# Shorter score look-ahead with filler matmuls in the last turn, earlier expert-row loads, and a reworked Pool phase for slot clearing, scatter and output bias

A Trainium2 kernel in raw Bass, reviewed for correctness before it was run.

## The reference

~~~python
import numpy as np
import jax
import jax.numpy as jnp
def _softmax(x, axis=-1):
    return jax.nn.softmax(x, axis=axis)
def _gelu(x):
    return jax.nn.gelu(x, approximate=True)
def _silu(x):
    return jax.nn.silu(x)
def _sigmoid(x):
    return jax.nn.sigmoid(x)
def _layernorm(x, axis=-1, eps=1e-05):
    m = jnp.mean(x, axis=axis, keepdims=True)
    v = jnp.var(x, axis=axis, keepdims=True)
    return (x - m) / jnp.sqrt(v + eps)
def _scatter_add(tgt, idx, src, axis=0):
    return tgt.at[idx].add(src)
def _segment_sum(src, seg, n):
    return jax.ops.segment_sum(src, seg, n)
kernel_name = 'mk_prb_d1_jaxref_r8_ab6775'
def setup_inputs(seed: int=0):
    np.random.seed(seed)
    _w = jnp.asarray
    def _L0_attn_setup():
        import jax, jax.numpy as jnp
        import numpy as np
        NUM_HEADS = 16
        PAD_ID = 0.0
        key = jax.random.key(seed)
        ks = jax.random.split(key, 9)
        B, T, C = (2, 256, 128)
        x = jax.random.normal(ks[0], (B, T, C), dtype=jnp.float32)
        lim = (6.0 / (C + C)) ** 0.5
        def w(k):
            return jax.random.uniform(k, (C, C), dtype=jnp.float32, minval=-lim, maxval=lim)
        def b(k):
            return jax.random.uniform(k, (C,), dtype=jnp.float32)
        return {'x': x, 'wq_w': w(ks[1]), 'wq_b': b(ks[2]), 'wk_w': w(ks[3]), 'wk_b': b(ks[4]), 'wv_w': w(ks[5]), 'wv_b': b(ks[6]), 'wo_w': w(ks[7]), 'wo_b': b(ks[8])}
    _L0_attn_in = _L0_attn_setup()
    def _L0_ffn_setup():
        import jax, jax.numpy as jnp
        import numpy as np
        N_EXP = 8
        TOP_K = 2
        CAPACITY_FACTOR = 1.25
        key = jax.random.key(seed)
        ks = jax.random.split(key, 5)
        B, T, D = (4, 128, 128)
        H = 4 * D
        E = N_EXP
        x = jax.random.normal(ks[0], (B, T, D), jnp.float32)
        gate_w = jax.random.normal(ks[1], (D, E), jnp.float32) * 0.02
        c_fc = jax.random.normal(ks[2], (E, D, H), jnp.float32) * 0.02
        fc_bias = jnp.zeros((E, 1, H), jnp.float32)
        c_proj = jax.random.normal(ks[3], (E, H, D), jnp.float32) * 0.02
        proj_bias = jnp.zeros((E, 1, D), jnp.float32)
        return dict(x=x, gate_w=gate_w, c_fc=c_fc, fc_bias=fc_bias, c_proj=c_proj, proj_bias=proj_bias)
    _L0_ffn_in = _L0_ffn_setup()
    _d = {'L0_attn_x': _L0_attn_in['x'], 'L0_attn_wq_w': _L0_attn_in['wq_w'], 'L0_attn_wq_b': _L0_attn_in['wq_b'], 'L0_attn_wk_w': _L0_attn_in['wk_w'], 'L0_attn_wk_b': _L0_attn_in['wk_b'], 'L0_attn_wv_w': _L0_attn_in['wv_w'], 'L0_attn_wv_b': _L0_attn_in['wv_b'], 'L0_attn_wo_w': _L0_attn_in['wo_w'], 'L0_attn_wo_b': _L0_attn_in['wo_b'], 'L0_ffn_gate_w': _L0_ffn_in['gate_w'], 'L0_ffn_c_fc': _L0_ffn_in['c_fc'], 'L0_ffn_fc_bias': _L0_ffn_in['fc_bias'], 'L0_ffn_c_proj': _L0_ffn_in['c_proj'], 'L0_ffn_proj_bias': _L0_ffn_in['proj_bias']}
    _x0 = _d['L0_attn_x']
    _d['L0_attn_x'] = jax.random.normal(jax.random.fold_in(jax.random.key(seed), 1), (8, 512, 128), dtype=_x0.dtype)
    del _x0
    return _d
def reference(L0_attn_x, L0_attn_wq_w, L0_attn_wq_b, L0_attn_wk_w, L0_attn_wk_b, L0_attn_wv_w, L0_attn_wv_b, L0_attn_wo_w, L0_attn_wo_b, L0_ffn_gate_w, L0_ffn_c_fc, L0_ffn_fc_bias, L0_ffn_c_proj, L0_ffn_proj_bias):
    def _L0_attn_ref(x, wq_w, wq_b, wk_w, wk_b, wv_w, wv_b, wo_w, wo_b):
        import jax, jax.numpy as jnp
        import numpy as np
        NUM_HEADS = 16
        PAD_ID = 0.0
        B, T, C = x.shape
        H = NUM_HEADS
        Dh = C // H
        scale = Dh ** (-0.5)
        q = (x @ wq_w.T + wq_b).reshape(B, T, H, Dh)
        k = (x @ wk_w.T + wk_b).reshape(B, T, H, Dh)
        v = (x @ wv_w.T + wv_b).reshape(B, T, H, Dh)
        scores = jnp.einsum('bthd,bshd->bhts', q, k) * scale
        key_mask = (x[:, :, 0] != PAD_ID)[:, None, None, :]
        scores = jnp.where(key_mask, scores, -jnp.inf)
        attn = jax.nn.softmax(scores, axis=-1)
        out = jnp.einsum('bhts,bshd->bthd', attn, v).reshape(B, T, C)
        return out @ wo_w.T + wo_b
    def _L0_ffn_ref(x, gate_w, c_fc, fc_bias, c_proj, proj_bias):
        import jax, jax.numpy as jnp
        import numpy as np
        N_EXP = 8
        TOP_K = 2
        CAPACITY_FACTOR = 1.25
        B, T, D = x.shape
        n = B * T
        E, k = (N_EXP, TOP_K)
        cap = int(CAPACITY_FACTOR * n * k / E)
        xt = x.reshape(n, D)
        logits = xt @ gate_w
        top_logits, top_idx = jax.lax.top_k(logits, k)
        masked = jnp.full_like(logits, -jnp.inf)
        masked = masked.at[jnp.arange(n)[:, None], top_idx].set(top_logits)
        router_probs = jax.nn.softmax(masked, axis=-1)
        exp_mask = jax.nn.one_hot(top_idx, E, dtype=jnp.int32)
        exp_mask = jnp.transpose(exp_mask, (1, 0, 2))
        exp_rank = jnp.cumsum(exp_mask.reshape(k * n, E), axis=0) - 1
        exp_rank = exp_rank.reshape(k, n, E)
        exp_mask = exp_mask * (exp_rank < cap).astype(jnp.int32)
        used_capacity = jnp.sum(exp_mask, axis=(0, 1))
        exp_rank = jnp.sum(exp_mask * exp_rank, axis=-1)
        exp_weights = exp_mask.astype(x.dtype) * router_probs[None]
        rank_oh = jax.nn.one_hot(exp_rank, cap, dtype=x.dtype)
        cb_weight = jnp.einsum('kne,knc->nec', exp_weights, rank_oh)
        sec_mask = (cb_weight != 0).astype(x.dtype)
        exp_batches = jnp.einsum('nec,nd->ecd', sec_mask, xt)
        h = jnp.einsum('ecd,edh->ech', exp_batches, c_fc) + fc_bias
        h = jax.nn.gelu(h, approximate=False)
        exp_out = jnp.einsum('ech,ehd->ecd', h, c_proj) + proj_bias
        out = jnp.einsum('nec,ecd->nd', cb_weight, exp_out)
        return out.reshape(B, T, D)
    x = L0_attn_x
    xn = _layernorm(x, axis=-1)
    x = x + _L0_attn_ref(xn, L0_attn_wq_w, L0_attn_wq_b, L0_attn_wk_w, L0_attn_wk_b, L0_attn_wv_w, L0_attn_wv_b, L0_attn_wo_w, L0_attn_wo_b) + _L0_ffn_ref(xn, L0_ffn_gate_w, L0_ffn_c_fc, L0_ffn_fc_bias, L0_ffn_c_proj, L0_ffn_proj_bias)
    return x
_drawn_inputs = setup_inputs
def setup_inputs(seed=0):
    import zlib
    import numpy as np
    out = dict(_drawn_inputs(seed))
    spreads = {'L0_ffn_fc_bias': (0.0, 0.625), 'L0_ffn_proj_bias': (0.0, 0.1)}
    factors = {'L0_attn_wk_b': 8.0}
    for name, (base, spread) in spreads.items():
        noise = np.random.default_rng([zlib.crc32(name.encode()), seed]).standard_normal(out[name].shape)
        drawn = base * np.exp(spread * noise) if base else spread * noise
        out[name] = jnp.asarray(drawn.astype(out[name].dtype))
    for name, factor in factors.items():
        out[name] = (out[name] * factor).astype(out[name].dtype)
    return out
~~~

## The kernel before

This version passed the check below.

Parts that the change does not touch are left out, as marked.

~~~python
from contextlib import ExitStack
import concourse.bass as bass
from concourse import mybir
from concourse.alu_op_type import AluOpType as ALU
F32 = mybir.dt.float32
F32R = mybir.dt.float32r
I32 = mybir.dt.int32
ACT = mybir.ActivationFunctionType
AX = mybir.AxisListType
P = 128
B, T, C = 8, 512, 128
H, DH = 16, 8
E, TOPK = 8, 2
HID = 4 * C
N = B * T
CAP = int(1.25 * N * TOPK / E)
SLOTS = E * CAP
NT = N // P
TT = T // P
HC = HID // P
ST = CAP // P
SCALE = float(DH) ** -0.5
EPS = 1e-5
MASKED = -float(2 ** 100)
UH = 8
UNITS = H // UH
GROUPS = 2 * TT
GB = UNITS * GROUPS
LEAD = 8
HALVES = 2 * UNITS
QUAD = 4
STRIP = P // QUAD
ROW_MASK = 3 * DH
ROW_MAX = ROW_MASK + 1
NR_MAX, NR_EXP = ROW_MASK + 1, ROW_MASK + 3
HI, LO = (1, 0), (0, 1)
BIGSLOT = 4.0 * SLOTS
CH = [(0, 512), (512, 512), (1024, 256)]
NCH = len(CH)
KN = TOPK * NT
EXPERTS_AFTER = 3
COMBINED_BY_POOL = 4
N_CONST, N_LATER = 8, 3
WR_DMAS, LOAD_DMAS, MAX_DMAS = 4, 8, 4
ZERO_DMAS = 10
D_FIRST = (LEAD + 4) * 2
D_TURN = GB * 2 + 3
D_EXPERTS_FROM = D_FIRST + EXPERTS_AFTER * D_TURN + D_TURN
GROUPS_BEFORE = (EXPERTS_AFTER + 1) * GB + 4
def put_after(i):
    return 4 + i * (GROUPS_BEFORE - 16) // KN
def got_after(i):
    return GROUPS_BEFORE + 1 + i * (B * GB - GROUPS_BEFORE - 4) // KN
COMBINED_AT = {GROUPS_BEFORE + 9 + 7 * b: b for b in range(COMBINED_BY_POOL, B - 1)}
class Count:
    def __init__(self, since=0):
        self.count, self.since = 0, since
    def step(self, k=1):
        self.count += k
        self.since += k
    def value(self, k=0):
        return self.count + k
def x_filled(b, g):
    n = b * GB + g
    experts_before = E * HC * NCH if n >= GROUPS_BEFORE else 0
    attn_turned = (n - 2) // GB if n >= 2 else 0
    return 1 + 4 * (n + 1) + (n + 3) // 4 + attn_turned + experts_before
def maxima_taken(m):
    return x_filled(0, 4 * (m - 1)) + 1 if m else 1
BETWEEN = [("rows", 0), ("rows", 1), ("results", 0), ("rows", 2), ("results", 1), ("results", 2)]
D_EXPERT = len(BETWEEN)
def rows_item(e, c):
    return D_EXPERTS_FROM + (NCH + (e - 1) * D_EXPERT + BETWEEN.index(("rows", c)) if e else c)
def results_end(e):
    return D_EXPERTS_FROM + NCH + (e + 1) * D_EXPERT - (NCH if e == E - 1 else 0)
def build(nc, x, wq, wk, wv, gate, wo, bq, bk, bv, bo, c_fc, fcb, c_proj, pjb, ident_d, prefix_d, keys_d, tail_d, out):
    with ExitStack() as ctx:
        def sb(name, shape, dt=F32):
            return ctx.enter_context(nc.sbuf_tensor(name, shape, dt))
        def ps(name, shape=(P, 512)):
            return ctx.enter_context(nc.psum_tensor(name, list(shape), F32))
        def sem(name):
            return ctx.enter_context(nc.semaphore(name))
        q_rows = nc.dram_tensor("q_rows", [B, H, ROW_MASK, T], F32, kind="Internal").ap()
        k_rows = nc.dram_tensor("k_rows", [B, H, ROW_MAX, T], F32, kind="Internal").ap()
        slot_x = nc.dram_tensor("slot_x", [SLOTS, C], F32, kind="Internal").ap()
        slot_y = nc.dram_tensor("slot_y", [SLOTS, C], F32, kind="Internal").ap()
# ... lines 88 to 100 left out
        K = [sb(f"K{u}", [P, 2, T], F32R) for u in range(UNITS)]
        Q = [sb(f"Q{u}", [P, 2, T], F32R) for u in range(UNITS)]
# ... lines 103 to 205 left out
        slot_y_v = slot_y.rearrange("(e s p) c -> e p s c", s=ST, p=P)
        def rows(t, b, k=0, n=TT):
            return t[:, bass.ds(b * TT + k, n), :]
        def wait(eng, s, value):
            if value > 0:
                eng.wait_ge(s, value)
# ... lines 212 to 222 left out
        def _(sp):
            def load_x(b):
                sp.dma_start(rows(acc, b), rows(x_v, b)).then_inc(s_xin[b], 16)
            load_x(0)
            sp.dma_start(ident[:], ident_d).then_inc(s_ident, 16)
# ... lines 228 to 231 left out
            sp.dma_start(wvg_s[:, C:C + E], gate).then_inc(s_const, 16)
            sp.dma_start(bv_s[:], bv.to_broadcast([P, C])).then_inc(s_const, 16)
            sp.dma_start(bo_s[:], bo.to_broadcast([P, C])).then_inc(s_const, 16)
            for b in range(2, B):
                load_x(b)
# ... lines 237 to 264 left out
                write_stacks(b, b % 2)
            load_quad(0, 0, 1)
            for b in range(6, B):
                write_stacks(b, b % 2)
                load_quad(0, 1, b % 2)
            for q in range(2):
                max_rows(0, q, q)
            def load_rows(e):
                sp.dma_start(xe[:], slot_x_v[e]).then_inc(s_xe, 16)
            def load_expert(e):
                q = e % 2
                sp.dma_start(wfc[q][:], c_fc[e]).then_inc(s_w[q], 16)
                sp.dma_start(wpj[q][:], c_pj_v[e]).then_inc(s_w[q], 16)
                sp.dma_start(fcb_s[q][:], fcb[e]).then_inc(s_w[q], 16)
                sp.dma_start(pjb_s[q][:], pjb[e].to_broadcast([P, C])).then_inc(s_w[q], 16)
            def experts():
                sp.wait_ge(s_put, KN * 16)
                load_rows(0)
                for e in range(E):
                    if e < E - 1:
                        sp.wait_ge(s_dd, rows_item(e, NCH - 1) + 1)
                        load_rows(e + 1)
                    sp.wait_ge(s_dd, results_end(e))
                    sp.dma_start(slot_y_v[e], ye[:]).then_inc(s_slot, 16)
                    if e + 2 < E:
                        load_expert(e + 2)
            c_pj_v = c_proj.rearrange("e (h p) c -> e p h c", p=P)
            def turn(b, with_experts, last):
                m = b * HALVES + 2
                if b == B - 2:
                    sp.wait_ge(s_x, x_filled(b, 3))
                    take_pool(0, 2)
                if last:
                    max_rows(1, 0, m)
                    max_rows(1, 1, m + 1)
                    take_pool(2, COMBINED_BY_POOL)
                    return
                sp.wait_ge(s_x, x_filled(b, 3))
                load_quad(b + 1, 0, 0)
                max_rows(1, 0, m)
# ... lines 305 to 318 left out
            def put_out(b):
                sp.dma_start(rows(out_v, b), rows(acc, b)).then_inc(s_out, 16)
            def take_pool(start, stop):
                for b in range(start, stop):
# ... lines 323 to 325 left out
            for b in range(COMBINED_BY_POOL, B):
                sp.wait_ge(s_comb, b + 1 - COMBINED_BY_POOL)
                put_out(b)
            sp.wait_ge(s_out, B * 16)
        @block.gpsimd
        def _(pool):
            for tile in (*Q, *K):
                nc.gpsimd.memset(tile[:].bitcast(F32), 1.0).then_inc(s_ones, 1)
            pool.wait_ge(s_const, N_CONST * 16)
            pool.wait_ge(s_later, N_LATER * 16)
            nc.gpsimd.memset(ones_r[:].bitcast(F32), 1.0)
            nc.gpsimd.tensor_copy(prefix_r[:], prefix[:]).then_inc(s_prefix, 1)
            def front(b, q):
                pool.wait_ge(s_xn, b + 1)
                pool.wait_ge(s_xT, b + 1)
                wait(pool, s_wm[q], b // 2 * 16)
                if b > 0:
                    add_bv(b - 1)
                nc.gpsimd.tensor_scalar(mrow[q][:], xT[q][0:1, :], 0.0, MASKED, ALU.is_equal, ALU.mult).then_inc(s_mask, 1)
                pool.wait_ge(s_mask, b + 1)
                pool.dma_start(k_rows[bass.ds(b, 1), :, ROW_MASK, :], mrow[q][:, None, :].bitcast(F32).to_broadcast([1, H, T])
                               ).then_inc(s_wm[q], 16)
            def add_bv(b):
                pool.wait_ge(s_ve, b * 2 + 2)
                nc.gpsimd.tensor_tensor(rows(v_all, b), rows(v_all, b), bv_s[:, None, :].to_broadcast([P, TT, C]), ALU.add)
            each_batch(front)
            add_bv(B - 1)
            for n in range(2):
                nc.gpsimd.memset(v_aug[n][:], 0.0).then_inc(s_fill, 1)
                pool.wait_ge(s_fill, 1 + 3 * n)
                for q in range(2):
                    va = v_aug[n][:].rearrange("p j (u r) c -> p (j u) r c", u=UNITS)
                    nc.gpsimd.memset(va[:, :, 4 * q:4 * q + 4, 16 + q], 1.0).then_inc(s_fill, 1)
            steps = [0]
            def link(ins):
                ins.then_inc(s_slots, 1)
                steps[0] += 1
                pool.wait_ge(s_slots, steps[0])
            pool.wait_ge(s_ranks, 1)
            pool.wait_ge(s_scan, 1)
            flat = [t.rearrange("p n e -> p (n e)") for t in (scan[:], total[:], rank[:], hot[:].bitcast(F32))]
            link(nc.gpsimd.tensor_tensor(flat[0], flat[0], flat[1], ALU.subtract))
            link(nc.gpsimd.tensor_tensor(flat[2], flat[0], flat[2], ALU.add))
            nc.gpsimd.tensor_tensor(scan[:], hot[:].bitcast(F32), keys[:, None, E:2 * E].to_broadcast([P, KN, E]), ALU.mult)
            link(nc.gpsimd.tensor_tensor(flat[2], flat[2], flat[3], ALU.mult))
            for half in (4, 2, 1):
                nc.gpsimd.tensor_tensor(rank[:, :, 0:half], rank[:, :, 0:half], rank[:, :, half:2 * half], ALU.add)
                link(nc.gpsimd.tensor_tensor(scan[:, :, 0:half], scan[:, :, 0:half], scan[:, :, half:2 * half], ALU.add))
            r_at, r_base = rank[:, :, 0], scan[:, :, 0]
            link(nc.gpsimd.tensor_scalar(keep[:], r_at, float(CAP), None, ALU.is_lt))
            link(nc.gpsimd.tensor_tensor(slot_f[:], r_at, keep[:], ALU.mult))
            link(nc.gpsimd.tensor_tensor(slot_f[:], slot_f[:], r_base, ALU.add))
            nc.gpsimd.tensor_copy(get_i[:], slot_f[:])
            link(nc.gpsimd.tensor_scalar(put_f[:], keep[:], -BIGSLOT, BIGSLOT, ALU.mult, ALU.add))
            link(nc.gpsimd.tensor_tensor(put_f[:], put_f[:], slot_f[:], ALU.add))
            pool.wait_ge(s_prob, 1)
            nc.gpsimd.tensor_tensor(wgt[:], prob[:], keep[:], ALU.mult)
            link(nc.gpsimd.tensor_copy(put_i[:], put_f[:]))
            for b in range(B):
                pool.wait_ge(s_wr[b], WR_DMAS * 16)
            per = SLOTS * C // P // ZERO_DMAS
            nc.gpsimd.memset(hid_f[:, 0:per], 0.0).then_inc(s_fill, 1)
            pool.wait_ge(s_xn, B)
            nc.gpsimd.tensor_tensor(acc[:], acc[:], bo_s[:, None, :].to_broadcast([P, NT, C]), ALU.add).then_inc(s_bo, 1)
            pool.wait_ge(s_fill, 7)
            for h in range(ZERO_DMAS):
                pool.dma_start(slot_x.rearrange("(p h r) c -> h p (r c)", p=P, h=ZERO_DMAS)[h], hid_f[:, 0:per]
                               ).then_inc(s_zero, 16)
                pool.wait_ge(s_zero, h * 16 + 16)
            for k in range(TOPK):
                for n in range(NT):
                    col = k * NT + n
                    pool.wait_ge(s_pv, put_after(col))
                    pool.indirect_dma_start(slot_x, bass.IndirectOffsetOnAxis(ap=put_i[:, col:col + 1], axis=0),
                                            xn_all[:, n, :], None, bounds_check=SLOTS - 1, oob_is_err=False
                                            ).then_inc(s_put, 16)
            for e in range(E):
                q = e % 2
                pool.wait_ge(s_w[q], e // 2 * 64 + 64)
                wide = "p (h c) -> p h c"
                nc.gpsimd.tensor_tensor(wfc_parts[q][0][:].rearrange(wide, c=P), wfc[q][:].rearrange(wide, c=P),
                                        ones[:, None, :].to_broadcast([P, HC, P]), ALU.mult).then_inc(s_split, 1)
                pool.wait_ge(s_split, e * 2 + 1)
                nc.gpsimd.tensor_tensor(wfc_parts[q][1][:], wfc[q][:], wfc_parts[q][0][:].bitcast(F32), ALU.subtract
                                        ).then_inc(s_split, 1)
            def combine(b):
                pool.wait_ge(s_get[b], TOPK * TT * 16)
                got = xn_all[:, b * TOPK * TT:(b + 1) * TOPK * TT, :].rearrange("p (k n) c -> p k n c", k=TOPK)
                weights = wgt[:].rearrange("p (k n) -> p k n", k=TOPK)[:, :, b * TT:(b + 1) * TT]
                for k in range(TOPK):
                    last = nc.gpsimd.tensor_tensor(got[:, k], got[:, k],
                                                   weights[:, k, :, None].to_broadcast([P, TT, C]), ALU.mult)
                link(last)
                link(nc.gpsimd.tensor_tensor(rows(acc, b), rows(acc, b), got[:, 0], ALU.add))
                nc.gpsimd.tensor_tensor(rows(acc, b), rows(acc, b), got[:, 1], ALU.add).then_inc(s_comb_p, 1)
            pool.wait_ge(s_slot, E * 16 + 16)
            for b in range(B):
                for k in range(TOPK):
                    for n in range(TT):
                        col = k * NT + b * TT + n
                        pool.wait_ge(s_pv, got_after((b * TOPK + k) * TT + n))
                        pool.indirect_dma_start(gathered(b, k * TT + n), None, slot_y,
                                                bass.IndirectOffsetOnAxis(ap=get_i[:, col:col + 1], axis=0),
                                                bounds_check=SLOTS - 1, oob_is_err=False).then_inc(s_get[b], 16)
                        if 0 < b <= COMBINED_BY_POOL and (k, n) == (0, 2):
                            combine(b - 1)
        @block.scalar
        def _(act):
# ... lines 434 to 440 left out
            def values(b):
                for h in range(2):
                    act.wait_ge(s_vg, b * 2 + h + 1)
                    pv = bD[h][:, 0, 0:2 * (C + E)].rearrange("p (n c) -> p n c", n=2)
                    nc.scalar.copy(rows(v_all, b, 2 * h, 2), pv[:, :, 0:C])
                    nc.scalar.copy(rows(logit, b, 2 * h, 2), pv[:, :, C:C + E]).then_inc(s_ve, 1)
            def front(b, q):
                act.wait_ge(s_var, b + 1)
# ... lines 449 to 454 left out
                act.wait_ge(s_tp, b + 1)
                wait(act, s_vg, (b - 1) * 2)
                wait(act, s_mask, b - 1)
                nc.scalar.copy(xT[q], bX[q][:]).then_inc(s_xT, 1)
            each_batch(front)
# ... lines 460 to 473 left out
            def maxima(m, q):
                wait(act, s_nq[q], m // 2 * (MAX_DMAS * 16))
                taken(nc.scalar.copy(nmT[q][:], next_x()[0:8, :]))
            def group(b, g, last=False, first=False):
# ... lines 478 to 486 left out
                for i in range(QUAD):
                    if i == 0:
                        wait(act, s_pv, n - 1)
                    if i == 3 and g == 2 and not first:
                        take_attnT()
# ... lines 492 to 494 left out
            def fill_v(b):
                wait(act, s_pv, (b - 1) * GB)
                if b == 0:
                    act.wait_ge(s_fill, 6)
# ... lines 499 to 534 left out
        def _(dve):
            chain = [0]
            def link(ins):
                ins.then_inc(s_chain, 1)
                chain[0] += 1
                dve.wait_ge(s_chain, chain[0])
            F = 2
            def moments(b, q):
                dve.wait_ge(s_xin[b], 16)
                for k in range(TT):
                    last = nc.vector.bn_stats(stats[q][:, k, :], rows(acc, b, k, 1).rearrange("p n c -> p (n c)"))
                last.then_inc(s_chain, 1)
                dve.wait_ge(s_chain, b * F + 1 if b == 0 else b * F)
                for k in range(TT):
                    last = nc.vector.bn_aggr(mv[q][:, k, :], stats[q][:, k, :])
                last.then_inc(s_var, 1)
            def norm(b, q):
                dve.wait_ge(s_std, b + 1)
                nc.vector.reciprocal(rstd[q][:], std[q][:]).then_inc(s_chain, 1)
                dve.wait_ge(s_chain, (b + 1) * F if b == B - 1 else (b + 1) * F + 1)
                for k in range(TT):
                    last = nc.vector.tensor_scalar(rows(xn_all, b, k, 1).rearrange("p n c -> p (n c)"),
                                                   rows(acc, b, k, 1).rearrange("p n c -> p (n c)"),
                                                   mv[q][:, k, 0:1], rstd[q][:, k:k + 1], ALU.subtract, ALU.mult)
                last.then_inc(s_xn, 1)
            def late(b, q):
                for w, bias in ((0, bq_s), (1, bk_s)):
                    dve.wait_ge(s_hi, b * 2 + w + 1)
                    nc.vector.scalar_tensor_tensor(out=parts[w, q][:, LO[w], :].bitcast(F32R), in0=bQK[w][:], scalar=bias[:],
                                                   in1=parts[w, q][:, HI[w], :], op0=ALU.add, op1=ALU.subtract).then_inc(s_lo, 1)
            def front(b, q):
                if b < B - 1:
# ... lines 567 to 575 left out
            chain[0] = B * F
            dve.wait_ge(s_later, N_LATER * 16)
            lg = logit[:]
            hot_k = hot[:].rearrange("p (k n) e -> p k n e", k=TOPK)
            wide = [P, NT, E]
            dve.wait_ge(s_ve, 2 * B)
            for k in range(TOPK):
                link(nc.vector.tensor_reduce(top[:, k, :], lg, AX.X, ALU.max))
# ... lines 584 to 597 left out
            def chained(ins):
                ins.then_inc(s_chain, 1)
                own.step()
                dve.wait_ge(s_chain, own.value())
            def bank():
                return bD[d.value() % 2]
            def take():
                dve.wait_ge(s_d, d.value(1))
            def scores_max(s):
                q, k = (s // TT) % 2, s % TT
                for pair in range(2):
                    take()
                    nc.vector.tensor_reduce(nmax[q][:, k, 2 * pair:2 * pair + 2], bank()[:], AX.X, ALU.max, negate=True
                                            ).then_inc(s_dd, 1)
                    d.step()
                if k == TT - 1:
                    dve.wait_ge(s_dd, d.value())
                    chained(nc.vector.tensor_copy(nmhl[q][:, :, :, 0], nmax[q][:]))
                    nc.vector.tensor_tensor(nmhl[q][:, :, :, 1], nmax[q][:], nmhl[q][:, :, :, 0].bitcast(F32), ALU.subtract
                                            ).then_inc(s_nm, 1)
            def normalise(u):
                take()
                src = bank()[:, 0, :].rearrange("p (k c) -> p k c", c=P)
                sums = bank()[:, 0, :].rearrange("p (kg c) -> p kg c", c=32)[:, :, 2 * DH:2 * DH + 2]
                chained(nc.vector.reciprocal(rsum[:].rearrange("p k g q -> p (k g) q"), sums))
                for q in range(2):
                    o = attn[:, :, u * 64 + q * 32:u * 64 + (q + 1) * 32].rearrange("p k (g c) -> p k g c", c=DH)
                    i0 = src.rearrange("p k (g c) -> p k g c", c=32)[:, :, :, DH * q:DH * (q + 1)]
                    last = nc.vector.tensor_tensor(o, i0, rsum[:, :, :, q:q + 1].to_broadcast([P, TT, 4, DH]), ALU.mult)
                last.then_inc(s_dd, 1)
                d.step()
            def take_out(b):
                dve.wait_ge(s_bo, 1)
                take()
                nc.vector.tensor_tensor(rows(acc, b), bank()[:, 0, :].rearrange("p (k c) -> p k c", c=C), rows(acc, b), ALU.add
                                        ).then_inc(s_dd, 1)
                d.step()
            def experts():
                def rows_in(e, c):
                    c0, w = CH[c]
                    dve.wait_ge(s_xhi, e * NCH + c + 1)
                    nc.vector.tensor_tensor(xeT[1][:, c0:c0 + w], bank()[:, 0, 0:w], xeT[0][:, c0:c0 + w].bitcast(F32),
                                        ALU.subtract).then_inc(s_dd, 1)
                    d.step()
                def results(e, c):
                    if c == 0:
                        dve.wait_ge(s_slot, e * 16 + 16)
                    take()
                    c0, w = CH[c]
                    k0, nk = c0 // P, w // P
                    nc.vector.tensor_tensor(ye[:, k0:k0 + nk, :], bank()[:, 0, 0:w].rearrange("p (k c) -> p k c", c=C),
                                            pjb_s[e % 2][:, None, :].to_broadcast([P, nk, C]), ALU.add).then_inc(s_dd, 1)
                    d.step()
                for c in range(NCH):
                    rows_in(0, c)
                for e in range(E - 1):
                    for kind, c in BETWEEN:
                        if kind == "rows":
                            rows_in(e + 1, c)
                        else:
                            results(e, c)
                for c in range(NCH):
                    results(E - 1, c)
            def combine(b):
                dve.wait_ge(s_get[b], TOPK * TT * 16)
                dve.wait_ge(s_dd, d.value())
                for k in range(TOPK):
                    for n in range(TT):
# ... lines 666 to 683 left out
            scores_max(0)
            dve.wait_ge(s_gexp, 1)
            chained(nc.vector.tensor_scalar(kmax[:], gap[:], 1.0, None, ALU.add))
            chained(nc.vector.reciprocal(prob[:, 0:NT], kmax[:]))
            nc.vector.tensor_tensor(prob[:, NT:KN], prob[:, 0:NT], gap[:], ALU.mult).then_inc(s_prob, 1)
            dve.wait_ge(s_ranks, 1)
            for e in range(E):
                last = nc.vector.tensor_tensor_scan(scan[:, :, e], ones[:, 0:KN], total[:, :, e], 0.0, ALU.mult, ALU.add)
# ... lines 692 to 696 left out
            def turn(b, with_experts, last):
                for g in range(4, GB):
                    group(b, g, last)
                if last:
                    dve.wait_ge(s_dd, d.value())
                    normalise(1)
                    take_out(b)
                    combine(B - 1)
                    return
                for g in range(4):
                    group(b + 1, g)
                if with_experts:
                    experts()
            each_turn(turn)
        @block.tensor
        def _(pe):
            def products(b, q):
                pe.wait_ge(s_xT, b + 1)
                pe.wait_ge(s_const, N_CONST * 16)
                for w, weights in ((0, wq_s), (1, wk_s)):
                    wait(pe, s_lo, b * 2 - 1 + w)
                    nc.tensor.matmul(bQK[w][:], weights[:], xT[q], start=True, stop=True).then_inc(s_qk, 1)
                for h in range(2):
                    wait(pe, s_ve, b * 2 - 1 + h)
                    for n in range(2):
                        k = 2 * h + n
                        last = nc.tensor.matmul(bD[h][:, 0, n * (C + E):(n + 1) * (C + E)], xT[q][:, k * P:(k + 1) * P], wvg_s[:],
                                                start=True, stop=True)
                    last.then_inc(s_vg, 1)
            def front(b, q):
                if b > 0:
                    products(b - 1, 1 - q)
                pe.wait_ge(s_xn, b + 1)
                wait(pe, s_xT, b - 1)
                for k in range(TT):
                    last = nc.tensor.transpose(bX[q][:, k * P:(k + 1) * P], rows(xn_all, b, k, 1).rearrange("p n c -> p (n c)"),
                                               ident[:])
                last.then_inc(s_tp, 1)
            pe.wait_ge(s_ident, 16)
            each_batch(front)
            products(B - 1, 1)
            d = Count()
            def free():
                wait(pe, s_dd, d.value(-1))
                return bD[d.value() % 2]
            def done(ins):
                ins.then_inc(s_d, 1)
                d.step()
            def strip(tile, q, h, rows_used, cols=slice(0, T)):
                return tile[STRIP * h:STRIP * h + rows_used, q, cols]
            x = Count()
            def next_x():
                wait(pe, s_xd, x.value(-2))
                return bX[x.value() % 3]
            def filled(ins):
                ins.then_inc(s_x, 1)
                x.step()
            def scores_for_max(b, u, s, pair):
                q, k = s // TT, s % TT
                if k == 0 and pair == 0:
                    pe.wait_ge(s_load[u][q], b * (LOAD_DMAS * 16) + LOAD_DMAS * 16)
                to = free()
                for n in range(2):
                    h = 2 * pair + n
                    rows_used = slice(STRIP * h, STRIP * h + NR_MAX)
                    last = nc.tensor.matmul(to[:, n, :], Q[u][rows_used, q, k * P:(k + 1) * P], K[u][rows_used, q, :],
                                            start=True, stop=True)
                done(last)
            def maxima(m, q):
                pe.wait_ge(s_nm, m + 1)
                to = next_x()
                for k in range(TT):
                    last = nc.tensor.transpose(to[0:8, k * P:(k + 1) * P],
                                               nmhl[q][:, k, :, :].rearrange("p h s -> p (h s)").bitcast(F32), ident[:])
                filled(last)
            def scores(b, g, h):
                u, q, j = g // GROUPS, (g % GROUPS) // 4, g % 4
                if j == 0 and h == 0:
                    pe.wait_ge(s_nq[q], (b * UNITS + u) * (MAX_DMAS * 16) + MAX_DMAS * 16)
                rows_used = slice(STRIP * h, STRIP * h + NR_EXP)
# ... lines 777 to 781 left out
            def with_v(b, g):
# ... lines 783 to 786 left out
                if g % GROUPS == 0:
                    wait(pe, s_pvo, b * UNITS + u)
                for h in range(QUAD):
                    last = nc.tensor.matmul(bPV[32 * h:32 * h + 32, :], v_aug[b % 2][:, j, u * UH + QUAD * q + h, :],
                                            probs[:, (g % 2) * 4 + h, :], start=(g % GROUPS == 0),
                                            stop=(g % GROUPS == GROUPS - 1))
                last.then_inc(s_pv, 1)
            def turned(src, to, n=TT):
                for k in range(n):
                    last = nc.tensor.transpose(to[:, k * P:(k + 1) * P], src(k), ident[:])
                return last
            def output_sums(b, u):
                pe.wait_ge(s_pvo, b * UNITS + u + 1)
                done(turned(lambda k: pv_s[:, k * P:(k + 1) * P], free()[:, 0, :]))
            def project(x_since):
                pe.wait_ge(s_xd, x.value(-x_since))
                to = free()
                for k in range(TT):
                    last = nc.tensor.matmul(to[:, 0, k * P:(k + 1) * P], attnT[:, k * P:(k + 1) * P], wo_s[:], start=True,
                                            stop=True)
                done(last)
            def attn_turned(since=2):
                pe.wait_ge(s_dd, d.value(-since))
                filled(turned(lambda k: attn[:, k, :], next_x()))
            def group(b, g, last=False, first=False):
                def ahead(pair):
                    head = g + LEAD
                    if head < GB:
                        scores_for_max(b, head // UH, head % UH, pair)
                    elif not last:
                        scores_for_max(b + 1, 0, head - GB, pair)
                if g % 4 == 1 and not (last and g // 4 == 3):
                    maxima(b * HALVES + g // 4 + 1, (g // 4 + 1) % 2)
                scores(b, g, 0)
                ahead(0)
                scores(b, g, 1)
                ahead(1)
                scores(b, g, 2)
                if g > 0:
                    with_v(b, g - 1)
                elif not first:
                    with_v(b - 1, GB - 1)
                if g == 1 and not first:
                    output_sums(b - 1, 1)
                if g == 2 and not first:
                    attn_turned()
                if g == 3 and not first:
                    project(4)
                if g == GROUPS + 1:
                    output_sums(b, 0)
                scores(b, g, 3)
            def experts():
                def rows_in(e, c):
                    pe.wait_ge(s_xe, e * 16 + 16)
                    c0, w = CH[c]
                    done(turned(lambda k: xe[:, c0 // P + k, :], free()[:, 0, :], w // P))
                    return d.value()
                def up(e, chunks):
                    q = e % 2
                    pe.wait_ge(s_split, e * 2 + 2)
                    for hc in range(HC):
                        for c, (c0, w) in enumerate(CH):
                            if hc == 0:
                                pe.wait_ge(s_xhi, e * NCH + c + 1)
                            hi, lo = (t[:, hc * P:(hc + 1) * P] for t in wfc_parts[q])
                            to = next_x()[:, 0:w]
                            nc.tensor.matmul(to, lo, xeT[0][:, c0:c0 + w], start=True, stop=False)
                            nc.tensor.matmul(to, hi, xeT[0][:, c0:c0 + w], start=False, stop=False)
                            if hc == 0:
                                pe.wait_ge(s_dd, chunks[c])
                            filled(nc.tensor.matmul(to, hi, xeT[1][:, c0:c0 + w], start=False, stop=True))
                            gelu_done[c] = x.value()
                gelu_done = [0] * NCH
                def down(e, c):
                    c0, w = CH[c]
                    pe.wait_ge(s_xd, gelu_done[c])
                    to = free()
                    for k in range(w // P):
                        for hc in range(HC):
                            last = nc.tensor.matmul(to[:, 0, k * P:(k + 1) * P], hid[:, hc, c0 + k * P:c0 + (k + 1) * P],
                                                    wpj[e % 2][:, hc, :], start=(hc == 0), stop=(hc == HC - 1))
                    done(last)
                chunks = [rows_in(0, c) for c in range(NCH)]
                for e in range(E - 1):
                    up(e, chunks)
                    chunks = []
                    for kind, c in BETWEEN:
                        if kind == "rows":
                            chunks.append(rows_in(e + 1, c))
                        else:
                            down(e, c)
                up(E - 1, chunks)
                for c in range(NCH):
                    down(E - 1, c)
            pe.wait_ge(s_ve, 2 * B)
            for pair in range(2):
                scores_for_max(0, 0, 0, pair)
            pe.wait_ge(s_lo, 2 * B)
            for _ in range(6):
                nc.tensor.matmul(bPV[:], ident[:], rows(xn_all, B - 1).rearrange("p n c -> p (n c)"), start=True, stop=True)
            pe.wait_ge(s_prefix, 1)
            pe.wait_ge(s_xT, B)
            pe.wait_ge(s_hot, 1)
            hot_f = hot[:].rearrange("p n e -> p (n e)")
            nc.tensor.matmul(bX[1][:], prefix_r[:], hot_f, start=True, stop=True)
            nc.tensor.matmul(bPV[:], ones_r[:], hot_f, start=True, stop=True).then_inc(s_rank, 1)
            def keep_clock(n):
                for _ in range(n):
                    nc.tensor.matmul(bPV[:], ones_r[:], hot_f, start=True, stop=True)
            for s in range(1, LEAD):
                if s == 2:
                    pe.wait_ge(s_ranks, 1)
                for pair in range(2):
                    if s >= 2:
                        keep_clock(3)
                    scores_for_max(0, 0, s, pair)
                if s == 5:
                    maxima(0, 0)
            keep_clock(4)
            for g in range(4):
                group(0, g, first=True)
            def turn(b, with_experts, last):
                for g in range(4, GB):
                    group(b, g, last)
                if last:
                    with_v(b, GB - 1)
                    output_sums(b, 1)
                    attn_turned(0)
                    project(0)
                    return
                for g in range(4):
                    group(b + 1, g)
                if with_experts:
                    experts()
            each_turn(turn)
def kernel(L0_attn_x, L0_attn_wq_w, L0_attn_wq_b, L0_attn_wk_w, L0_attn_wk_b, L0_attn_wv_w, L0_attn_wv_b, L0_attn_wo_w,
# ... lines 923 to 926 left out
    def turned(w):
        return np.ascontiguousarray(np.asarray(w).T)
    tail = np.zeros((5, 2, T), np.float32)
    tail[0:2, 0] = 1.0
# ... lines 931 to 933 left out
    ins = {
# ... lines 935 to 944 left out
        "keys": np.tile(keys, (P, 1)),
# ... lines 946 to 949 left out
    for name, a in ins.items():
        a = np.ascontiguousarray(a)
        arrays[f"in_{name}"] = a
        args.append(nc.dram_tensor(f"in_{name}", a.shape, mybir.dt.from_np(a.dtype), kind="ExternalInput").ap())
    out = nc.dram_tensor("out_0", [N, C], F32, kind="ExternalOutput").ap()
# ... lines 955 to 958 left out
~~~

## The change

The change tightens the schedule around the attention turns. It computes row maxima seven heads ahead instead of eight and issues filler matmuls where the last turn has no look-ahead work, so the tensor clock stays up. Pool overlaps the DMAs that zero `slot_x`, starts the scatter sooner, and adds the output bias batch by batch between scatters instead of in one long instruction. SP prefetches the rows of the expert after next, not only of the next, before it waits for the current expert's results.

~~~diff
--- before.py
+++ after.py
@@ -25,9 +25,9 @@
 UH = 8
 UNITS = H // UH
 GROUPS = 2 * TT
 GB = UNITS * GROUPS
-LEAD = 8
+LEAD = 7
 HALVES = 2 * UNITS
 QUAD = 4
 STRIP = P // QUAD
 ROW_MASK = 3 * DH
@@ -47,12 +47,12 @@
 D_TURN = GB * 2 + 3
 D_EXPERTS_FROM = D_FIRST + EXPERTS_AFTER * D_TURN + D_TURN
 GROUPS_BEFORE = (EXPERTS_AFTER + 1) * GB + 4
 def put_after(i):
-    return 4 + i * (GROUPS_BEFORE - 16) // KN
+    return 1 + i * (GROUPS_BEFORE - 12) // KN
 def got_after(i):
     return GROUPS_BEFORE + 1 + i * (B * GB - GROUPS_BEFORE - 4) // KN
-COMBINED_AT = {GROUPS_BEFORE + 9 + 7 * b: b for b in range(COMBINED_BY_POOL, B - 1)}
+COMBINED_AT = {GROUPS_BEFORE + 13 + 7 * b: b for b in range(COMBINED_BY_POOL, B - 1)}
 class Count:
     def __init__(self, since=0):
         self.count, self.since = 0, since
     def step(self, k=1):
@@ -279,12 +279,14 @@
                 sp.dma_start(pjb_s[q][:], pjb[e].to_broadcast([P, C])).then_inc(s_w[q], 16)
             def experts():
                 sp.wait_ge(s_put, KN * 16)
                 load_rows(0)
+                sp.wait_ge(s_dd, rows_item(0, NCH - 1) + 1)
+                load_rows(1)
                 for e in range(E):
-                    if e < E - 1:
-                        sp.wait_ge(s_dd, rows_item(e, NCH - 1) + 1)
-                        load_rows(e + 1)
+                    if e + 2 < E:
+                        sp.wait_ge(s_dd, rows_item(e + 1, NCH - 1) + 1)
+                        load_rows(e + 2)
                     sp.wait_ge(s_dd, results_end(e))
                     sp.dma_start(slot_y_v[e], ye[:]).then_inc(s_slot, 16)
                     if e + 2 < E:
                         load_expert(e + 2)
@@ -384,22 +386,26 @@
             for b in range(B):
                 pool.wait_ge(s_wr[b], WR_DMAS * 16)
             per = SLOTS * C // P // ZERO_DMAS
             nc.gpsimd.memset(hid_f[:, 0:per], 0.0).then_inc(s_fill, 1)
-            pool.wait_ge(s_xn, B)
-            nc.gpsimd.tensor_tensor(acc[:], acc[:], bo_s[:, None, :].to_broadcast([P, NT, C]), ALU.add).then_inc(s_bo, 1)
             pool.wait_ge(s_fill, 7)
             for h in range(ZERO_DMAS):
                 pool.dma_start(slot_x.rearrange("(p h r) c -> h p (r c)", p=P, h=ZERO_DMAS)[h], hid_f[:, 0:per]
                                ).then_inc(s_zero, 16)
-                pool.wait_ge(s_zero, h * 16 + 16)
+                wait(pool, s_zero, h * 16)
+            pool.wait_ge(s_xn, B)
+            pool.wait_ge(s_zero, ZERO_DMAS * 16)
             for k in range(TOPK):
                 for n in range(NT):
                     col = k * NT + n
                     pool.wait_ge(s_pv, put_after(col))
                     pool.indirect_dma_start(slot_x, bass.IndirectOffsetOnAxis(ap=put_i[:, col:col + 1], axis=0),
                                             xn_all[:, n, :], None, bounds_check=SLOTS - 1, oob_is_err=False
                                             ).then_inc(s_put, 16)
+                    if col < 2 * B and col % 2 == 1:
+                        b = col // 2
+                        nc.gpsimd.tensor_tensor(rows(acc, b), rows(acc, b), bo_s[:, None, :].to_broadcast([P, TT, C]),
+                                                ALU.add).then_inc(s_bo, 1)
             for e in range(E):
                 q = e % 2
                 pool.wait_ge(s_w[q], e // 2 * 64 + 64)
                 wide = "p (h c) -> p h c"
@@ -626,9 +632,9 @@
                     last = nc.vector.tensor_tensor(o, i0, rsum[:, :, :, q:q + 1].to_broadcast([P, TT, 4, DH]), ALU.mult)
                 last.then_inc(s_dd, 1)
                 d.step()
             def take_out(b):
-                dve.wait_ge(s_bo, 1)
+                dve.wait_ge(s_bo, b + 1)
                 take()
                 nc.vector.tensor_tensor(rows(acc, b), bank()[:, 0, :].rearrange("p (k c) -> p k c", c=C), rows(acc, b), ALU.add
                                         ).then_inc(s_dd, 1)
                 d.step()
@@ -735,8 +741,9 @@
             pe.wait_ge(s_ident, 16)
             each_batch(front)
             products(B - 1, 1)
             d = Count()
+            hot_f = hot[:].rearrange("p n e -> p (n e)")
             def free():
                 wait(pe, s_dd, d.value(-1))
                 return bD[d.value() % 2]
             def done(ins):
@@ -814,8 +821,10 @@
                     if head < GB:
                         scores_for_max(b, head // UH, head % UH, pair)
                     elif not last:
                         scores_for_max(b + 1, 0, head - GB, pair)
+                    else:
+                        nc.tensor.matmul(free()[:, 1, :], ones_r[:], hot_f, start=True, stop=True)
                 if g % 4 == 1 and not (last and g // 4 == 3):
                     maxima(b * HALVES + g // 4 + 1, (g // 4 + 1) % 2)
                 scores(b, g, 0)
                 ahead(0)
@@ -886,9 +895,8 @@
                 nc.tensor.matmul(bPV[:], ident[:], rows(xn_all, B - 1).rearrange("p n c -> p (n c)"), start=True, stop=True)
             pe.wait_ge(s_prefix, 1)
             pe.wait_ge(s_xT, B)
             pe.wait_ge(s_hot, 1)
-            hot_f = hot[:].rearrange("p n e -> p (n e)")
             nc.tensor.matmul(bX[1][:], prefix_r[:], hot_f, start=True, stop=True)
             nc.tensor.matmul(bPV[:], ones_r[:], hot_f, start=True, stop=True).then_inc(s_rank, 1)
             def keep_clock(n):
                 for _ in range(n):
@@ -897,9 +905,9 @@
                 if s == 2:
                     pe.wait_ge(s_ranks, 1)
                 for pair in range(2):
                     if s >= 2:
-                        keep_clock(3)
+                        keep_clock(8 if (s, pair) == (2, 0) else 3)
                     scores_for_max(0, 0, s, pair)
                 if s == 5:
                     maxima(0, 0)
             keep_clock(4)
~~~

## The check

The check is the build for the chip, then a run in the instruction-level simulator with its race detector on. The run must end, and the outputs must be finite and agree with the reference within bounds. The ways it can end:

A. it passes
B. a data race: two accesses to the same memory (SBUF, PSUM or DRAM) that nothing orders, a PSUM bank conflict among them
C. a semaphore race: a wait that different increments can meet, or an increment or clear that is not ordered with a wait and can change what the wait sees
D. deadlock or hang: instructions wait on each other for ever, whether the build finds the cycle, the simulator stops, or the run times out
E. NaN or inf turns up in an output or on the way
F. wrong values: finite, but they differ from the reference by more than the check allows
G. a read of memory that was never written or still holds another tile's data, or an access out of bounds
H. the build refuses the kernel: no space, an operand or instruction that the hardware rules do not allow, or a check of the builder such as low-precision accumulation
I. the chip stops the program with an error

## The review, before the run

**Zeroing of `slot_x` (least trusted).** The old loop issued one DMA and waited `h * 16 + 16`, so only one DMA on `s_zero` was ever in flight. The new loop issues DMA h and then runs `wait(pool, s_zero, h * 16)`.
- For h=0 the helper emits no wait. DMA 1 is issued while DMA 0 may still be running, and Pool then waits for 16.
- At that point 32 increments are possible, 16 from each DMA, and nothing orders the two DMAs. The wait for 16 can be met by DMA 0, by DMA 1 or by a mixture.
- The same holds for h=2 to 9: the wait for 16h runs with DMA h−1 and DMA h both possibly open.
- The Trainium skill, "DMA: Bandwidth & Descriptors", says that two in-flight DMAs sharing a semaphore can satisfy an intermediate count before the earlier one has landed. It also says that one queue does not order completions.

The data stays safe. The ten destinations are disjoint, the source is constant, and `pool.wait_ge(s_zero, ZERO_DMAS * 16)` takes the full count before the first scatter. The intermediate waits are still ambiguous to a detector that checks semaphores.

The DMA semaphores shown elsewhere avoid this. `s_xin[b]`, `s_wr[b]` and `s_get[b]` are split per batch. `s_put`, `s_const` and `s_out` are awaited only at full count. `s_xe` and `s_slot` have one DMA open at a time.

**LEAD = 7.** The maxima of half m are transposed in group 4(m−1)+1 and need head 4m+3. That head is now issued in group 4m−4, one group earlier. For m=1, head 7 is issued in group 0 and needed in group 1. This is tight but ordered by `pe.wait_ge(s_nm, m + 1)`.
- `D_FIRST` becomes 22, which is 14 items for heads 0 to 6 plus 8 for four groups. `D_TURN` stays 32+3, so `D_EXPERTS_FROM` is 162 and matches PE's `done` calls.
- Q and K reuse is safe. Head 7 is read in group 0, and SP reloads only after later scores, through `x_filled`.
- `nmhl[q]` is rewritten seven groups after PE read it.
- The omitted DVE loops are assumed to use `LEAD`.

**Filler matmuls.** They run for g=9 to 15 of the last turn and write `free()[:, 1, :]`. `free()` waits for `s_dd >= d-1`, so the previous reader of that buffer (item d−2) has finished. `normalise` and `take_out` read only bank 0. No `done` is called, so the counts agree. `hot` and `ones_r` were ordered earlier by `s_hot` and `s_prefix`. Both operands are finite, and the result is never read.

**Bias.** Pool adds batch b after scatter column 2b+1 and increments `s_bo`; DVE waits for `b + 1`. Only Pool increments, in program order. Column 15 needs `s_pv >= 14`, while the first `take_out` comes at group 19, so there is no cycle. `pool.wait_ge(s_xn, B)` still protects the normalisation reads of `acc`.

**Scatter throttle.** `put_after(63)` is 1+55=56. PE reaches 67 before it blocks on the experts, so it is safe.

**Expert rows.** All eight loads are issued. `load_rows(e + 2)` waits for `rows_item(e + 1, 2) + 1`, which is offset 7 for e=0, before `results_end(0)` at offset 9. The single `xe` buffer is therefore refilled only after its last transpose was consumed. The write of expert e is issued before `results(e+1, 0)` needs it.

**Combine.** The DVE points become 109, 116 and 123 for batches 4, 5 and 6. Their `take_out` points are 83, 99 and 115. Their gathers need `s_pv` of 103, 110 and 117, all reached by then.

**Clock filler.** `keep_clock(8)` follows the `s_ranks` wait that frees `bPV`.

**Numerics.** The arithmetic is unchanged: x plus bias is still formed before the projection is added.

The main alternative is that the simulator treats DMAs of one Pool queue as completing in order, in which case the version passes.

A 0.29, B 0.04, C 0.58, D 0.04, E 0.01, F 0.02, G 0.01, H 0.01, I 0.00

Forecast: C

## The result

The version failed with a semaphore race.

~~~text
SemaphoreRace: Pool (I-781) waits for semaphore $166 s_zero >= 16, which can be met by Pool (I-778) (incremented it to 16) and also by Pool (I-779) (incremented it to 32): on hardware the wait may pass after either.
~~~

## The repair

A later version passed the same check. Against the failing version:

~~~diff
--- before.py
+++ after.py
@@ -188,19 +188,19 @@
         s_d = sem("s_d")
         s_dd = sem("s_dd")
         s_nm = sem("s_nm")
         s_nq = [sem("s_nq0"), sem("s_nq1")]
         s_vaug = sem("s_vaug")
         s_w = [sem("s_w0"), sem("s_w1")]
         s_xe = sem("s_xe")
         s_xhi = sem("s_xhi")
         s_split = sem("s_split")
-        s_zero = sem("s_zero")
+        s_zero = [sem("s_zero0"), sem("s_zero1")]
         s_slot = sem("s_slot")
         s_get = [sem(f"s_get{b}") for b in range(B)]
         s_comb_p = sem("s_comb_p")
         s_comb = sem("s_comb")
         s_out = sem("s_out")
         x_v = x.rearrange("(n p) c -> p n c", p=P)
         out_v = out.rearrange("(n p) c -> p n c", p=P)
         slot_x_v = slot_x.rearrange("(e s p) c -> e p s c", s=ST, p=P)
         slot_y_v = slot_y.rearrange("(e s p) c -> e p s c", s=ST, p=P)
@@ -384,22 +384,22 @@
             nc.gpsimd.tensor_tensor(wgt[:], prob[:], keep[:], ALU.mult)
             link(nc.gpsimd.tensor_copy(put_i[:], put_f[:]))
             for b in range(B):
                 pool.wait_ge(s_wr[b], WR_DMAS * 16)
             per = SLOTS * C // P // ZERO_DMAS
             nc.gpsimd.memset(hid_f[:, 0:per], 0.0).then_inc(s_fill, 1)
             pool.wait_ge(s_fill, 7)
             for h in range(ZERO_DMAS):
                 pool.dma_start(slot_x.rearrange("(p h r) c -> h p (r c)", p=P, h=ZERO_DMAS)[h], hid_f[:, 0:per]
-                               ).then_inc(s_zero, 16)
-                wait(pool, s_zero, h * 16)
+                               ).then_inc(s_zero[h % 2], 16)
+                wait(pool, s_zero[1 - h % 2], (h + 1) // 2 * 16)
             pool.wait_ge(s_xn, B)
-            pool.wait_ge(s_zero, ZERO_DMAS * 16)
+            pool.wait_ge(s_zero[(ZERO_DMAS - 1) % 2], ZERO_DMAS // 2 * 16)
             for k in range(TOPK):
                 for n in range(NT):
                     col = k * NT + n
                     pool.wait_ge(s_pv, put_after(col))
                     pool.indirect_dma_start(slot_x, bass.IndirectOffsetOnAxis(ap=put_i[:, col:col + 1], axis=0),
                                             xn_all[:, n, :], None, bounds_check=SLOTS - 1, oob_is_err=False
                                             ).then_inc(s_put, 16)
                     if col < 2 * B and col % 2 == 1:
                         b = col // 2
~~~

## Why

The fault is in the loop on Pool that clears `slot_x`:

- `pool.dma_start(...)` with `.then_inc(s_zero, 16)`
- `wait(pool, s_zero, h * 16)`

**Before the change.** The wait was `pool.wait_ge(s_zero, h * 16 + 16)`. Each DMA had to finish before the next was issued. Only one DMA was ever open on `s_zero`, so each wait named exactly one completion.

**After the change.** The wait trails by one DMA, so that two can overlap.
- At h=0 the value is 0. The helper tests `if value > 0`, so no wait is emitted.
- At h=1 the second DMA is issued with the first still possibly open. The wait is then for 16.

Only h=1 gives a wait for 16, because the value is `h * 16`. So I-781 is that wait, I-778 is the DMA of h=0 and I-779 is the DMA of h=1. The message prints the values that fit: I-778 raises the count to 16 and I-779 to 32.

The wait is meant for the first DMA. Nothing orders the two completions, and both add to the same count. The Trainium skill page "DMA: Bandwidth & Descriptors" says why: the 16 SDMA engines finish independently. Early completions of a later DMA can therefore fill a count meant for an earlier one. The same pattern recurs at h=2 to 9. The tool's message names only the wait for 16, so the later ones follow from the code alone.

**The repair.** It splits the semaphore by parity, `s_zero = [sem("s_zero0"), sem("s_zero1")]`. The increment goes to `s_zero[h % 2]`, and the wait is `wait(pool, s_zero[1 - h % 2], (h + 1) // 2 * 16)`.
- At h=1 it waits for 16 on `s_zero[0]`, where only DMA 0 has been issued.
- At h=2 it waits for 16 on `s_zero[1]`, where only DMA 1 has been issued.
- At h=3 it waits for 32 on `s_zero[0]`, reached only by DMAs 0 and 2.
- At h=9 it waits for 80 on `s_zero[0]`, which is all five even DMAs.

Before DMA h+1 is issued, DMA h−1 has been waited for on the semaphore the two share. Each semaphore has at most one DMA open, while two DMAs still overlap in all.

The final wait is changed to suit: `s_zero[(ZERO_DMAS - 1) % 2]` for `ZERO_DMAS // 2 * 16`, which is `s_zero[1]` at 80. Together with the h=9 wait it covers all ten DMAs before the first scatter.

This is a cure and not a silencing. Each wait now means what it says. Every line of the repair serves this one fault: the declaration, the increment, the wait in the loop and the final wait.

**The rest of the change.** The repaired version keeps `LEAD = 7`, the filler matmuls, the new `put_after` and `COMBINED_AT`, the bias adds per batch and the earlier expert rows, and it passed. None of them had a fault that this check finds.

**What is not settled.** The evidence does not show whether the checker would have reported other waits of the failing version after this one. It also does not show whether dropping the intermediate waits and keeping only the wait for 160 would pass (not run).

## On a chip

On a chip the intermediate waits could pass early, as the skill page on DMA describes for DMAs that share a semaphore, so more clearing DMAs than intended could be open at once. By the code no wrong data follows: the ten destinations are disjoint, the source is not rewritten during the loop, and `pool.wait_ge(s_zero, ZERO_DMAS * 16)` needs all 160 increments before the first scatter. No chip run is shown.

## The review in hindsight

The review was right in letter, line and mechanism. The deciding step was to run the new loop for h=0 and h=1. It saw that the helper emits nothing for 0, and then that "32 increments are possible, 16 from each DMA, and nothing orders the two DMAs". It then kept the question of data apart from the question of the semaphore. The full wait before the scatter makes the data safe, which lowered B without lowering C.

Comparison with the other DMA semaphores helped. Those it listed are split, awaited only at full count, or have one DMA open at a time, and `s_zero` broke that habit.

One statement is right but can be carried further: "the wait for 16h runs with DMA h−1 and DMA h both possibly open". The wait for 16 can itself be met by a mixture of DMAs 0 and 1. At h=2, three DMAs can therefore be open, and the throttle to two is not guaranteed. This does not alter the forecast.

Its main alternative, that the simulator would treat DMAs of one Pool queue as completing in order, did not hold: whatever order the simulator ran them in, its detector did not count on one when it judged this wait. The skill page it cited already says that a queue does not order completions.

## What to carry to other kernels

When a loop goes from waiting for each DMA to waiting one behind, check whether two DMAs are open on the same semaphore at the moment of an intermediate wait. If so, and the wait is for less than everything issued on that semaphore, the count cannot tell which one landed, even on one queue; here the checker rejected it although a later full wait made the data safe. Give each in-flight slot its own semaphore, as the parity split does here, check that a slot's DMA has been waited for before the next one is issued on its semaphore, and check that the last waits still cover every DMA.
